# A change to a kernel

A Trainium2 kernel in Tile for eight cores. Each change is traced through the code before it is run; then its result is given, and at the end why.

## The inputs

From the reference program:

~~~python
kernel_name = 'mk_adaln_d1_jaxref_r4_15fa87'
_drawn_inputs = setup_float32
def setup_float32(seed: int=0):
    np.random.seed(seed)
    _w = jnp.asarray
    def _L0_attn_setup():
        import jax, jax.numpy as jnp
        import numpy as np
        import math
        B, L, D, H = (32, 128, 1024, 32)
        HD = D // H
        key = jax.random.key(0)
        ks = jax.random.split(key, 9)
        s = 1.0 / math.sqrt(D)
        return {'x': jax.random.normal(ks[0], (B, L, D), jnp.float32), 'Wq': jax.random.normal(ks[1], (D, D), jnp.float32) * s, 'bq': jax.random.normal(ks[2], (D,), jnp.float32) * s, 'Wk': jax.random.normal(ks[3], (D, D), jnp.float32) * s, 'bk': jax.random.normal(ks[4], (D,), jnp.float32) * s, 'Wv': jax.random.normal(ks[5], (D, D), jnp.float32) * s, 'bv': jax.random.normal(ks[6], (D,), jnp.float32) * s, 'Wo': jax.random.normal(ks[7], (D, D), jnp.float32) * s, 'bo': jax.random.normal(ks[8], (D,), jnp.float32) * s}
    _L0_attn_in = _L0_attn_setup()
    def _L0_ffn_setup():
        import jax, jax.numpy as jnp
        import numpy as np
        LORA_SCALE = 16.0 / jnp.sqrt(16.0)
        TOP_K = 2
        key = jax.random.key(0)
        k1, k2, k3, k4 = jax.random.split(key, 4)
        B_, S, D, O, E, R = (4, 512, 1024, 1024, 4, 16)
        x = jax.random.normal(k1, (B_, S, D), dtype=jnp.float32)
        router_w = jax.random.normal(k2, (E, D), dtype=jnp.float32) * 0.02
        A = jax.random.normal(k3, (E, R, D), dtype=jnp.float32) * 0.02
        B = jax.random.normal(k4, (O,), dtype=jnp.float32)
        B = jax.random.normal(k4, (E, O, R), dtype=jnp.float32) * 0.02
        return {'x': x, 'router_w': router_w, 'A': A, 'B': B}
    _L0_ffn_in = _L0_ffn_setup()
    _L0_c = _w((lambda *s: np.random.randn(*s).astype(np.float32) * 0.05)(4, 1024))
    _L0_wmod = _w((lambda *s: np.random.randn(*s).astype(np.float32) * 0.05)(1024, 6 * 1024) * 1024 ** (-0.5))
    _d = {'L0_attn_x': _L0_attn_in['x'], 'L0_attn_Wq': _L0_attn_in['Wq'], 'L0_attn_bq': _L0_attn_in['bq'], 'L0_attn_Wk': _L0_attn_in['Wk'], 'L0_attn_bk': _L0_attn_in['bk'], 'L0_attn_Wv': _L0_attn_in['Wv'], 'L0_attn_bv': _L0_attn_in['bv'], 'L0_attn_Wo': _L0_attn_in['Wo'], 'L0_attn_bo': _L0_attn_in['bo'], 'L0_ffn_router_w': _L0_ffn_in['router_w'], 'L0_ffn_A': _L0_ffn_in['A'], 'L0_ffn_B': _L0_ffn_in['B'], 'L0_c': _L0_c, 'L0_wmod': _L0_wmod}
    _x0 = _d['L0_attn_x']
    _d['L0_attn_x'] = jax.random.normal(jax.random.fold_in(jax.random.key(0), 1), (4, 1024, 1024), dtype=_x0.dtype)
    del _x0
    return _d
def setup_float32(seed=0):
    import zlib
    import numpy as np
    out = dict(_drawn_inputs(seed))
    spreads = {}
    factors = {'L0_attn_bq': 61.738, 'L0_attn_bk': 64.0, 'L0_attn_bv': 6.779, 'L0_attn_bo': 7.477}
    for name, (base, spread) in spreads.items():
        noise = np.random.default_rng([zlib.crc32(name.encode()), seed]).standard_normal(out[name].shape)
        drawn = base * np.exp(spread * noise) if base else spread * noise
        out[name] = jnp.asarray(drawn.astype(out[name].dtype))
    for name, factor in factors.items():
        out[name] = (out[name] * factor).astype(out[name].dtype)
    return out
def setup_inputs():
    return {k: jnp.asarray(v).astype(jnp.bfloat16) for k, v in setup_float32(0).items()}
~~~

## The kernel

This version passes the check below.

~~~python
import concourse.bass as bass
from concourse import mybir
from concourse.masks import make_identity
A = mybir.AluOpType
AF = mybir.ActivationFunctionType
BF = mybir.dt.bfloat16
F32 = mybir.dt.float32
G8 = [list(range(8))]
def input_shard_spec():
    return {}
NC = 4
LORA_SCALE = 4.0
EPS = 1e-5
def kernel(tc, ins, outs):
    nc = tc.nc
    V, S, G, T, SY = nc.vector, nc.scalar, nc.gpsimd, nc.tensor, nc.sync
    x_in = ins["L0_attn_x"]
    out = outs[0]
    pid_s = SY.partition_id()
    half_s = SY.snap(pid_s % 2)
    batch_s = SY.snap(pid_s // 2)
    slot_s = SY.snap((pid_s // 2) * 2)
    pid_v = V.partition_id()
    slot_v = V.snap((pid_v // 2) * 2)
    half_v = V.snap((pid_v % 2) * 128)
    batch_v = V.snap(pid_v // 2)
    from contextlib import ExitStack
    with ExitStack() as st:
        E = st.enter_context
        const = E(tc.sbuf_pool(name="const", bufs=1))
        keep = E(tc.sbuf_pool(name="keep", bufs=1))
        work = E(tc.sbuf_pool(name="work", bufs=2))
        ppool = E(tc.sbuf_pool(name="ppool", bufs=5))
        small = E(tc.sbuf_pool(name="small", bufs=4))
        dram = E(tc.tile_pool(name="dram", bufs=1, space=bass.MemoryType.DRAM))
        psS = E(tc.psum_pool(name="psS", bufs=2))
        psA = E(tc.psum_pool(name="psA", bufs=2))
        psM = E(tc.psum_pool(name="psM", bufs=2))
        woT = keep.tile([128, 8, 8, 128], BF, name="woT")
        modall = const.tile([128, 8, 24], F32, name="modall")
        at_recv = {}
        for c in range(NC):
            for g in range(4):
                if c < NC - 1:
                    at_recv[c, g] = dram.tile([8, 128, 256], BF, name=f"atr{c}{g}")
                else:
                    at_recv[c, g] = keep.tile([128, 8, 256], BF, name=f"atr{c}{g}")
        o_recv = [dram.tile([8, 128, 1024], BF, name="or0")]
        o_recv += [keep.tile([128, 8, 1024], BF, name=f"or{c}") for c in (1, 2)]
        or3 = keep.tile([128, 2, 8, 512], BF, name="or3")
        shared = [modall[:], woT[:]] + [at_recv[c, g][:] for c in range(NC) for g in range(4)]
        shared += [o[:] for o in o_recv] + [or3[:, 0], or3[:, 1]]
        cc = E(tc.collective(replica_groups=G8, shared_outs=shared, sems=2 + 4 * NC + NC + 1))
        sem_mod = cc.sems[0]
        sem_at = {(c, g): cc.sems[1 + c * 4 + g] for c in range(NC) for g in range(4)}
        sem_wo = cc.sems[-1]
        sem_o = [cc.sems[1 + 4 * NC + c] for c in range(NC + 1)]
        E(tc.manual_schedule())
        S.preload_act_table_set("natural_log_exp_and_others")
        ident = const.tile([128, 128], BF, name="ident")
        make_identity(nc, ident[:])
        ones = const.tile([128, 128], BF, name="ones")
        V.memset(ones[:], 1.0)
        eps = const.tile([128, 1], F32, name="eps")
        V.memset(eps[:], EPS)
        c32 = const.tile([32, 128], BF, name="c32")
        SY.dma_start(out=c32[:], in_=ins["L0_c"].rearrange("b (k p) -> (b k) p", p=128))
        or1f = o_recv[1][:].rearrange("p a b -> p (a b)")
        or2f = o_recv[2][:].rearrange("p a b -> p (a b)")
        or3f = or3[:].rearrange("p n a b -> p (n a b)")
        wmod = or2f[:, 0:6144].rearrange("p (k n) -> p k n", k=8)
        ar_raw = or2f[0:68, 6144:7168]
        b_raw = or2f[:, 7168:7680].rearrange("p (o e r) -> p o e r", o=8, e=4)
        wraw = {"q": or1f[:, 0:4096], "k": or1f[:, 4096:8192], "v": or3f[:, 0:4096]}
        wraw = {nm: w.rearrange("p (m d) -> p m d", m=4) for nm, w in wraw.items()}
        wo_raw = or3f[:, 4096:5120]
        dg = or3f[:, 5120:6144].rearrange("p (o c) -> p o c", o=8)
        sbB = or3f[:, 6144:7168].rearrange("p (o c) -> p o c", o=8)
        xt = {}
        def load_x(c):
            xt[c] = work.tile([128, 2, 1024], BF, name="xt")
            SY.dma_start(out=xt[c][:], in_=x_in[bass.ds(batch_s, 1), c * 256:(c + 1) * 256, :].rearrange("o (t p) d -> p (o t) d", p=128))
        def load_w(nm):
            SY.dma_start(out=wraw[nm], in_=ins[f"L0_attn_W{nm}"][bass.ds(half_s * 512, 512), :].rearrange("(m p) d -> p m d", p=128))
        load_w("q")
        brow = const.tile([4, 128], BF, name="brow")
        SY.dma_start(out=brow[:], in_=ins["L0_attn_bq"][bass.ds(half_s * 512, 512)].rearrange("(k p) -> k p", p=128))
        bvrow = const.tile([1, 512], BF, name="bvrow")
        SY.dma_start(out=bvrow[:], in_=ins["L0_attn_bv"][bass.ds(half_s * 512, 512)][None, :])
        wmod_v = ins["L0_wmod"].rearrange("(k p) n -> p k n", p=128)
        for h in range(2):
            SY.dma_start(out=wmod[:, 4 * h:4 * h + 4], in_=wmod_v[:, 4 * h:4 * h + 4, bass.ds(pid_s * 768, 768)])
        load_x(0)
        wT = {nm: keep.tile([128, 8, 512], BF, name=f"w{nm}T") for nm in ("q", "k", "v")}
        ev = [0]
        def evac(dst, src):
            ev[0] += 1
            if ev[0] % 2:
                S.activation(dst, src, AF.Copy)
            else:
                V.tensor_copy(dst, src)
        def w_transpose(nm):
            for kk in range(2):
                p = psS.tile([128, 4, 512], BF, name="s", tag="s")
                for k4 in range(4):
                    for m in range(4):
                        T.transpose(p[:, k4, m * 128:(m + 1) * 128],
                                    wraw[nm][:, m, (kk * 4 + k4) * 128:(kk * 4 + k4 + 1) * 128], ident[:])
                for hh in range(2):
                    evac(wT[nm][:, kk * 4 + hh * 2:kk * 4 + hh * 2 + 2, :], p[:, hh * 2:hh * 2 + 2, :])
        pt = psM.tile([128, 512], BF, name="m", tag="m")
        cs = const.tile([32, 128], BF, name="cs")
        ce = const.tile([32, 128], F32, name="ce")
        S.activation(ce[:], c32[:], AF.Exp, scale=-1.0)
        V.tensor_scalar(ce[:], ce[:], 1.0, None, op0=A.add)
        V.reciprocal(ce[:], ce[:])
        V.tensor_tensor(cs[:], ce[:], c32[:], op=A.mult)
        T.transpose(pt[:, 0:32], cs[:], ident[0:32, 0:32])
        T.transpose(pt[:, 32:36], brow[:], ident[0:4, 0:4])
        sT = const.tile([128, 4, 8], BF, name="sT")
        V.tensor_copy(sT[:], pt[:, 0:32].rearrange("p (b k) -> p b k", b=4))
        bqT = const.tile([128, 4], F32, name="bqT")
        V.tensor_copy(bqT[:], pt[:, 32:36])
        bvB = const.tile([128, 512], F32, name="bvB")
        pb = psM.tile([128, 512], F32, name="m", tag="m")
        T.matmul(pb[:], lhsT=ones[0:1, :], rhs=bvrow[:], start=True, stop=True)
        V.tensor_copy(bvB[:], pb[:])
        w_transpose("q")
        pm = psM.tile([128, 6, 4], F32, name="m", tag="m")
        for j in range(6):
            for k in range(8):
                T.matmul(pm[:, j, :], lhsT=wmod[:, k, j * 128:(j + 1) * 128], rhs=sT[:, :, k],
                         start=(k == 0), stop=(k == 7))
        mods = const.tile([128, 24], F32, name="mods")
        V.tensor_copy(mods[:], pm[:].rearrange("p j b -> p (j b)"))
        inc = cc.remote_dma_broadcast_einops(modall[:], mods[:], remote_sem=sem_mod, repeat="R p c -> S p R c")
        cc.wait_inc(sem_mod, inc, acquire=[modall[:]])
        for nm in ("k", "v"):
            V.tensor_copy(wraw[nm][0:1, 0, 0:1], mods[0:1, 0:1])
            load_w(nm)
        borow = const.tile([1, 1024], BF, name="borow")
        def load_rest():
            SY.dma_start(out=wo_raw, in_=ins["L0_attn_Wo"][bass.ds(pid_s * 128, 128), :])
            SY.dma_start(out=borow[:], in_=ins["L0_attn_bo"][None, :])
            SY.dma_start(out=ar_raw[0:64], in_=ins["L0_ffn_A"].rearrange("e r d -> (e r) d"))
            SY.dma_start(out=ar_raw[64:68], in_=ins["L0_ffn_router_w"][:, :])
            for e in range(4):
                SY.dma_start(out=b_raw[:, :, e, :], in_=ins["L0_ffn_B"][e].rearrange("(o p) r -> p o r", p=128))
        load_x(1)
        xn = {}
        def layernorm(c):
            xn[c] = xt[c]
            mv = small.tile([128, 2, 2], F32, name="mv")
            rs = small.tile([128, 2], F32, name="rs")
            for t in range(2):
                stt = small.tile([128, 2, 6], F32, name="stt")
                for i in range(2):
                    V.bn_stats(stt[:, i, :], xt[c][:, t, i * 512:(i + 1) * 512])
                    yield 400
                V.bn_aggr(mv[:, t], stt[:])
            S.activation(rs[:], mv[:, :, 1], AF.Ln, bias=eps[:])
            S.activation(rs[:], rs[:], AF.Exp, scale=-0.5)
            yield 300
            for t in range(2):
                V.tensor_scalar(xn[c][:, t, :], xt[c][:, t, :], mv[:, t, 0:1], rs[:, t:t + 1], op0=A.subtract, op1=A.mult)
        for _ in layernorm(0):
            pass
        w_transpose("k")
        mrt = const.tile([128, 48], F32, name="mrt")
        mr = mrt[:]
        V.tensor_copy(mr.rearrange("p (r j) -> p r j", r=8).unsqueeze(1),
                      modall[:].rearrange("p r (j b) -> p b r j", b=4)[:, bass.ds(batch_v, 1)])
        sa, sb = mr[:, 0:8], mr[:, 24:32]
        ca1 = const.tile([128, 8], F32, name="ca1")
        V.tensor_scalar(ca1[:], mr[:, 8:16], 1.0, None, op0=A.add)
        hT = {}
        def make_hT(c):
            hT[c] = work.tile([128, 8, 256], BF, name="hT")
            for q in range(2):
                p = psM.tile([128, 4, 256], BF, name="m", tag="m")
                for k4 in range(4):
                    k = q * 4 + k4
                    for t in range(2):
                        T.transpose(p[:, k4, t * 128:(t + 1) * 128], xn[c][:, t, k * 128:(k + 1) * 128], ident[:])
                for k4 in range(4):
                    k = q * 4 + k4
                    V.tensor_scalar(hT[c][:, k, :], p[:, k4, :], ca1[:, k:k + 1], sa[:, k:k + 1], op0=A.mult, op1=A.add)
                yield 550
        qT = keep.tile([128, 4, 1024], BF, name="qT")
        kT = keep.tile([128, 4, 1024], BF, name="kT")
        v_sb = keep.tile([128, 8, 512], BF, name="v_sb")
        def proj_qk(c, m):
            cs_ = slice(c * 256, (c + 1) * 256)
            p = psM.tile([128, 2, 256], F32, name="m", tag="m")
            for i, nm in enumerate(("q", "k")):
                for k in range(8):
                    T.matmul(p[:, i, :], lhsT=wT[nm][:, k, m * 128:(m + 1) * 128], rhs=hT[c][:, k, :],
                             start=(k == 0), stop=(k == 7))
                    if k % 4 == 3:
                        yield 450
            V.tensor_scalar(qT[:, m, cs_], p[:, 0, :], bqT[:, m:m + 1], None, op0=A.add)
            V.tensor_copy(kT[:, m, cs_], p[:, 1, :])
        def proj_v(c, t):
            p = psM.tile([128, 512], F32, name="m", tag="m")
            for k in range(8):
                T.matmul(p[:], lhsT=hT[c][:, k, t * 128:(t + 1) * 128], rhs=wT["v"][:, k, :],
                         start=(k == 0), stop=(k == 7))
                if k % 2 == 1:
                    yield 450
            V.tensor_tensor(v_sb[:, c * 2 + t, :], p[:], bvB[:], op=A.add)
        scale = 32 ** -0.5
        fillers = []
        def fill(ns, until=None):
            while fillers and (until is not None or ns > 0):
                key, gen = fillers[0]
                try:
                    ns -= next(gen)
                except StopIteration:
                    fillers.pop(0)
                    if until is not None and key == until:
                        return
            return ns
        done = set()
        def need(key):
            if any(k == key for k, _ in fillers):
                fill(0, until=key)
        later = []
        def after(n, fn):
            later.append([n, fn])
        def tick():
            for item in list(later):
                item[0] -= 1
                if item[0] <= 0:
                    later.remove(item)
                    item[1]()
        accs = {}
        prev = [None]
        credit = [0]
        def av(c, g, i, ps_):
            if i == 0:
                accs[c, g] = psA.tile([128, 2, 256], F32, name="acc", tag="a")
            acc = accs[c, g]
            last = i == c
            if last:
                need(("v", c, 1))
            for kk in range(2):
                kb = 2 * i + kk
                if last and kk == 1:
                    pc, qs = slice(256, 384), slice(128, 256)
                else:
                    pc, qs = slice(kk * 256, kk * 256 + 256), slice(0, 256)
                for what in range(2):
                    for h in range(4):
                        lhs = v_sb[:, kb, g * 128 + h * 32:g * 128 + h * 32 + 32] if what == 0 else ones[:, 0:32]
                        T.matmul(acc[h * 32:h * 32 + 32, what, qs], lhsT=lhs, rhs=ps_[h // 2][:, h % 2, pc],
                                 start=(kb == 0 and what == 0), stop=(last and kk == 1), skip_group_check=True,
                                 tile_position=(0, h * 32))
            if last:
                after(1, lambda: normalize(c, g, acc))
        def normalize(c, g, acc):
            rl = work.tile([128, 256], F32, name="rl")
            S.activation(rl[:], acc[:, 1, :], AF.Ln)
            S.activation(rl[:], rl[:], AF.Exp, scale=-1.0)
            on = work.tile([128, 256], BF, name="on", bufs=3)
            V.tensor_tensor(on[:], acc[:, 0, :], rl[:], op=A.mult)
            def send():
                dst = at_recv[c, g]
                pat = "R p q -> S R p q" if c < NC - 1 else "R p q -> S p R q"
                n = cc.remote_dma_broadcast_einops(dst[:], on[:], remote_sem=sem_at[c, g], repeat=pat)
                cc.wait_inc(sem_at[c, g], n, acquire=[dst[:]])
            after(1, send)
        def period(c, g, i, rate, wide):
            if i == 0:
                need(("qk", c, g))
            q0 = c * 256
            sps = [psS.tile([128, 2, 512], F32, name="s", tag="s") for _ in range(2)]
            pts = [ppool.tile([128, 2, 512], BF, name="pt") for _ in range(2)]
            def s_mm(kk, h):
                kb = 2 * i + kk
                if i == c and kk == 1:
                    so, qs = slice(256, 384), slice(q0 + 128, q0 + 256)
                else:
                    so, qs = slice(kk * 256, kk * 256 + 256), slice(q0, q0 + 256)
                r = h * 32
                T.matmul(sps[h // 2][:, h % 2, so], lhsT=kT[r:r + 32, g, kb * 128:(kb + 1) * 128],
                         rhs=qT[r:r + 32, g, qs], start=True, stop=True, tile_position=(r, 0))
            def soft(hp):
                w = 512 if i < c else 384
                S.activation(pts[hp][:, :, 0:w], sps[hp][:, :, 0:w], AF.Exp, scale=scale)
                if i == c:
                    dv = pts[hp][:].rearrange("p h (b q) -> p h b q", b=2)[:, :, :, 0:128]
                    G.affine_select(out=dv, in_=dv, pattern=[[0, 2], [0, 2], [1, 128]], compare_op=A.is_ge,
                                    fill=0.0, base=0, channel_multiplier=-1)
            if wide:
                for kk in range(2):
                    for h in range(4):
                        s_mm(kk, h)
                soft(0)
                soft(1)
                tick()
                credit[0] = fill(credit[0] + rate) or 0
            else:
                for hp in range(2):
                    for kk in range(2):
                        for hh in range(2):
                            s_mm(kk, hp * 2 + hh)
                    soft(hp)
                    if hp == 0:
                        credit[0] = fill(credit[0] + rate) or 0
                tick()
            if prev[0] is not None:
                av(*prev[0])
            prev[0] = (c, g, i, pts)
        def attention(c, rate, wide):
            for g in range(4):
                for i in range(c + 1):
                    period(c, g, i, rate, wide)
        def run(*gens):
            for g_ in gens:
                for _ in g_:
                    pass
        def pre(c):
            yield from layernorm(c)
            yield from make_hT(c)
            if c + 2 < NC:
                load_x(c + 2)
        def add_qkv(c):
            fillers.append((("hT", c), pre(c)))
            fillers.append((("qk", c, 0), proj_qk(c, 0)))
            for t in range(2):
                fillers.append((("v", c, t), proj_v(c, t)))
            for m in range(1, 4):
                fillers.append((("qk", c, m), proj_qk(c, m)))
        cb1 = const.tile([128, 8], F32, name="cb1")
        gates = {}
        def make_gates():
            V.tensor_scalar(cb1[:], mr[:, 32:40], 1.0, None, op0=A.add)
            for nm, off, fac in (("a", 16, 1.0), ("b", 40, LORA_SCALE)):
                sg = const.tile([128, 8], F32, name=f"sg{nm}")
                ab = const.tile([128, 8], F32, name=f"ab{nm}")
                gv = mr[:, off:off + 8]
                V.tensor_scalar(sg[:], gv, 0.0, 2.0, op0=A.is_ge, op1=A.mult)
                V.tensor_scalar(sg[:], sg[:], -1.0, fac, op0=A.add, op1=A.mult)
                V.scalar_tensor_tensor(ab[:], gv, -1.0, gv, op0=A.mult, op1=A.max)
                V.scalar_tensor_tensor(ab[:], ab[:], 0.25, sg[:], op0=A.max, op1=A.mult)
                gates[nm] = ab
        gaB = const.tile([128, 1024], BF, name="gaB")
        def wo_share():
            p = psM.tile([128, 8, 128], BF, name="m", tag="m")
            for k in range(8):
                T.transpose(p[:, k, :], wo_raw[:, k * 128:(k + 1) * 128], ident[:])
            wo_mine = const.tile([128, 8, 128], BF, name="wo_mine")
            V.tensor_copy(wo_mine[:], p[:])
            n = cc.remote_dma_broadcast_einops(woT[:], wo_mine[:], remote_sem=sem_wo, repeat="R p k o -> S p R k o")
            cc.wait_inc(sem_wo, n, acquire=[woT[:]])
            yield 560
        def wo_scale():
            make_gates()
            yield 300
            for o in range(8):
                V.tensor_scalar(dg[:, o, :], ident[:], gates["a"][:, o:o + 1], None, op0=A.mult)
            for i in range(2):
                p = psM.tile([128, 512], F32, name="m", tag="m")
                for o in range(4):
                    T.matmul(p[:, o * 128:(o + 1) * 128], lhsT=ones[:], rhs=dg[:, i * 4 + o, :], start=True, stop=True)
                V.tensor_copy(gaB[:, i * 512:(i + 1) * 512], p[:])
            V.tensor_tensor(bo_b[:], borow[:], gaB[0:1, :], op=A.mult)
            yield 600
            for o in range(8):
                V.tensor_tensor(woT[:, o], woT[:, o],
                                gaB[:, o * 128:(o + 1) * 128].unsqueeze(1).to_broadcast([128, 8, 128]), op=A.mult)
                yield 300
        bo_b = const.tile([1, 1024], BF, name="bo_b")
        aT = const.tile([128, 8, 68], BF, name="aT")
        aTs = const.tile([128, 8, 68], BF, name="aTs")
        biasM = const.tile([128, 68], F32, name="biasM")
        bTs = const.tile([64, 1024], BF, name="bTs")
        def prep_ffn():
            p = psM.tile([128, 8, 68], BF, name="m", tag="m")
            for k in range(8):
                T.transpose(p[:, k, :], ar_raw[:, k * 128:(k + 1) * 128], ident[0:68, 0:68])
            V.tensor_copy(aT[:], p[:])
            for k in range(8):
                V.tensor_scalar(aTs[:, k, :], aT[:, k, :], cb1[:, k:k + 1], None, op0=A.mult)
                V.tensor_scalar(sbB[:, k, :], ones[:], sb[:, k:k + 1], None, op0=A.mult)
                yield 150
            p = psM.tile([128, 68], F32, name="m", tag="m")
            for k in range(8):
                T.matmul(p[:], lhsT=sbB[:, k, :], rhs=aT[:, k, :], start=(k == 0), stop=(k == 7))
            V.tensor_copy(biasM[:], p[:])
            bv_ = b_raw.rearrange("p o e r -> p o (e r)")
            for o in range(8):
                V.tensor_scalar(bv_[:, o, :], bv_[:, o, :], gates["b"][:, o:o + 1], None, op0=A.mult)
            yield 300
            p = psM.tile([64, 1024], BF, name="m", tag="m")
            for o in range(8):
                T.transpose(p[:, o * 128:(o + 1) * 128], bv_[:, o, :], ident[:])
            V.tensor_copy(bTs[:], p[:])
            yield 2000
        iota = const.tile([128, 4], F32, name="iota")
        for e in range(4):
            V.memset(iota[:, e:e + 1], float(e))
        l8s = []
        for i in range(2):
            l8 = const.tile([128, 8], F32, name=f"l8{i}")
            V.memset(l8[:], -3.0e38)
            l8s.append(l8)
        def post(c):
            if c < NC - 1:
                at = work.tile([128, 2, 4, 128], BF, name="at")
                for g in range(4):
                    SY.dma_start(out=at[:, :, g, :],
                                 in_=at_recv[c, g][bass.ds(slot_s, 2), :, bass.ds(half_s * 128, 128)].rearrange("r p q -> p r q"))
            else:
                at = work.tile([128, 2, 4, 128], BF, name="at")
                for g in range(4):
                    V.tensor_copy(at[:, :, g, :], at_recv[c, g][:, bass.ds(slot_v, 2), bass.ds(half_v, 128)])
            xo = work.tile([128, 1024], BF, name="xo")
            SY.dma_start(out=xo[:], in_=x_in.rearrange("b (c h p) d -> c b h p d", c=NC, h=2)[c][bass.ds(batch_s, 1), bass.ds(half_s, 1)].rearrange("a b p d -> p (a b d)"))
            yield 800
            x1 = work.tile([128, 1024], F32, name="x1", bufs=1)
            stt = small.tile([128, 2, 6], F32, name="stt")
            for n in range(2):
                p = psM.tile([128, 512], F32, name="m", tag="m")
                T.matmul(p[:], lhsT=ones[0:1, :], rhs=bo_b[:, n * 512:(n + 1) * 512], start=True, stop=False)
                for i, (g, j) in enumerate([(g, j) for g in range(4) for j in range(2)]):
                    T.matmul(p[:], lhsT=at[:, j, g, :], rhs=woT[:, n * 4:n * 4 + 4, j * 4 + g, :],
                             start=False, stop=(i == 7))
                    if i % 2 == 1:
                        yield 430
                V.tensor_tensor(x1[:, n * 512:(n + 1) * 512], p[:], xo[:, n * 512:(n + 1) * 512], op=A.add)
                V.bn_stats(stt[:, n, :], x1[:, n * 512:(n + 1) * 512])
            mv = small.tile([128, 2], F32, name="mv")
            V.bn_aggr(mv[:], stt[:])
            yield 500
            rs = small.tile([128, 1], F32, name="rs1")
            S.activation(rs[:], mv[:, 1:2], AF.Ln, bias=eps[:])
            S.activation(rs[:], rs[:], AF.Exp, scale=-0.5)
            x2 = work.tile([128, 1024], BF, name="x2", bufs=1)
            V.tensor_scalar(x2[:], x1[:], mv[:, 0:1], rs[:], op0=A.subtract, op1=A.mult)
            yield 800
            p = psM.tile([128, 8, 128], BF, name="m", tag="m")
            for k in range(8):
                T.transpose(p[:, k, :], x2[:, k * 128:(k + 1) * 128], ident[:])
            h2T = work.tile([128, 8, 128], BF, name="h2T", bufs=1)
            V.tensor_copy(h2T[:], p[:])
            yield 600
            p = psM.tile([128, 68], F32, name="m", tag="m")
            for k in range(8):
                T.matmul(p[:], lhsT=h2T[:, k, :], rhs=aTs[:, k, :], start=(k == 0), stop=(k == 7))
            yield 300
            mid = small.tile([128, 64], F32, name="mid")
            l8 = l8s[c % 2]
            V.tensor_tensor(l8[:, 0:4], p[:, 64:68], biasM[:, 64:68], op=A.add)
            V.tensor_tensor(mid[:], p[:, 0:64], biasM[:, 0:64], op=A.add)
            mx = small.tile([128, 8], F32, name="mx")
            ix = small.tile([128, 8], mybir.dt.uint32, name="ix")
            V.max(mx[:], l8[:])
            V.max_index(ix[:], mx[:], l8[:])
            ixf = small.tile([128, 2], F32, name="ixf")
            V.tensor_copy(ixf[:], ix[:, 0:2])
            nm = small.tile([128, 1], F32, name="nm")
            V.tensor_scalar(nm[:], mx[:, 0:1], -1.0, None, op0=A.mult)
            yield 500
            ex = small.tile([128, 4], F32, name="ex")
            S.activation(ex[:], l8[:, 0:4], AF.Exp, bias=nm[:])
            k1 = small.tile([128, 4], F32, name="k1")
            V.tensor_scalar(k1[:], iota[:], ixf[:, 0:1], None, op0=A.is_equal)
            V.scalar_tensor_tensor(k1[:], iota[:], ixf[:, 1:2], k1[:], op0=A.is_equal, op1=A.add)
            gs = small.tile([128, 1], F32, name="gs")
            V.tensor_tensor(k1[:], k1[:], ex[:], op=A.mult)
            V.reduce_sum(gs[:], k1[:], axis=mybir.AxisListType.X)
            V.reciprocal(gs[:], gs[:])
            V.tensor_scalar(k1[:], k1[:], gs[:], None, op0=A.mult)
            gm = small.tile([128, 4, 16], BF, name="gm")
            V.tensor_tensor(gm[:], mid[:].rearrange("p (e r) -> p e r", e=4), k1[:].unsqueeze(2).to_broadcast([128, 4, 16]), op=A.mult)
            yield 700
            p = psM.tile([64, 128], BF, name="m", tag="m")
            T.transpose(p[:], gm[:].rearrange("p e r -> p (e r)"), ident[:])
            gmT = small.tile([64, 128], BF, name="gmT")
            V.tensor_copy(gmT[:], p[:])
            yield 300
            ot = work.tile([128, 1024], BF, name="ot", bufs=1)
            for n in range(2):
                p = psM.tile([128, 512], F32, name="m", tag="m")
                T.matmul(p[:], lhsT=gmT[:], rhs=bTs[:, n * 512:(n + 1) * 512], start=True, stop=True)
                V.tensor_tensor(ot[:, n * 512:(n + 1) * 512], p[:], x1[:, n * 512:(n + 1) * 512], op=A.add)
            yield 500
            ov = out.rearrange("b (c h p) d -> c b h p d", c=NC, h=2)[c]
            if c < NC - 1:
                dst = o_recv[c]
                pat = "R p q -> S R p q" if c < 1 else "R p q -> S p R q"
                n = cc.remote_dma_broadcast_einops(dst[:], ot[:], remote_sem=sem_o[c], repeat=pat)
                cc.wait_inc(sem_o[c], n, acquire=[dst[:]])
                after(4, lambda: store(c, ov, dst))
            else:
                for n in range(2):
                    dst = or3[:, n]
                    k = cc.remote_dma_broadcast_einops(dst, ot[:, n * 512:(n + 1) * 512], remote_sem=sem_o[c + n],
                                                       repeat="R p q -> S p R q")
                    cc.wait_inc(sem_o[c + n], k, acquire=[dst])
                    for i in range(4):
                        SY.dma_start(out=ov[i, :, :, n * 512:(n + 1) * 512].rearrange("h p d -> p h d"),
                                     in_=dst[:, 2 * i:2 * i + 2, :])
        def store(c, ov, dst):
                if c < 1:
                    SY.dma_start(out=ov, in_=dst[:].rearrange("(b h) p d -> b h p d", h=2))
                else:
                    for i in range(4):
                        SY.dma_start(out=ov[i].rearrange("h p d -> p h d"), in_=dst[:, 2 * i:2 * i + 2, :])
        for _ in make_hT(0):
            pass
        run(proj_qk(0, 0))
        w_transpose("v")
        run(proj_v(0, 0), proj_v(0, 1))
        load_x(2)
        load_rest()
        for m in range(1, 4):
            fillers.append((("qk", 0, m), proj_qk(0, m)))
        for c in range(1, NC):
            add_qkv(c)
            if c == 1:
                fillers.append((("wo",), wo_share()))
            if c == 2:
                fillers += [(("wos",), wo_scale()), (("ffn",), prep_ffn()), (("post", 0), post(0))]
        attention(0, 2500, True)
        attention(1, 2000, True)
        attention(2, 1700, True)
        fillers += [(("post", c), post(c)) for c in (1, 2)]
        attention(3, 1300, False)
        av(*prev[0])
        for _ in range(3):
            tick()
        need(("post", 2))
        while later:
            tick()
        run(post(3))
        while later:
            tick()
~~~

## The check

Each version is built for the chip and then run in the instruction-level simulator with its race detector on. The run must end, and the outputs must be finite and agree with the reference within bounds. A version can fail by a data race, a semaphore race, a deadlock, NaN or inf, wrong values, a read of memory that it has not written, or a refusal by the build. The simulator fills memory that was never written with NaN and refuses most reads of bytes that still belong to an earlier tile. Tile gives a tile its slot at its first write; tiles of one tag take their slots in the order in which the code first writes them, while other ready work may be reordered; a deadlock over slots is found when the kernel is built.

## Change 1, to the kernel above

~~~diff
--- before.py
+++ after.py
@@ -156,11 +156,11 @@
                 stt = small.tile([128, 2, 6], F32, name="stt")
                 for i in range(2):
                     V.bn_stats(stt[:, i, :], xt[c][:, t, i * 512:(i + 1) * 512])
-                    yield 400
                 V.bn_aggr(mv[:, t], stt[:])
+                yield 0
             S.activation(rs[:], mv[:, :, 1], AF.Ln, bias=eps[:])
             S.activation(rs[:], rs[:], AF.Exp, scale=-0.5)
-            yield 300
+            yield 0
             for t in range(2):
                 V.tensor_scalar(xn[c][:, t, :], xt[c][:, t, :], mv[:, t, 0:1], rs[:, t:t + 1], op0=A.subtract, op1=A.mult)
         for _ in layernorm(0):
@@ -233,6 +233,16 @@
                 if item[0] <= 0:
                     later.remove(item)
                     item[1]()
+        sides = []
+        starts = {}
+        def side_step():
+            ns = 0
+            for gen in list(sides):
+                try:
+                    ns += next(gen)
+                except StopIteration:
+                    sides.remove(gen)
+            return ns
         accs = {}
         prev = [None]
         credit = [0]
@@ -298,7 +308,7 @@
                 soft(0)
                 soft(1)
                 tick()
-                credit[0] = fill(credit[0] + rate) or 0
+                credit[0] = fill(credit[0] + rate - side_step()) or 0
             else:
                 for hp in range(2):
                     for kk in range(2):
@@ -306,7 +316,7 @@
                             s_mm(kk, hp * 2 + hh)
                     soft(hp)
                     if hp == 0:
-                        credit[0] = fill(credit[0] + rate) or 0
+                        credit[0] = fill(credit[0] + rate - side_step()) or 0
                 tick()
             if prev[0] is not None:
                 av(*prev[0])
@@ -314,16 +324,21 @@
         def attention(c, rate, wide):
             for g in range(4):
                 for i in range(c + 1):
+                    sides.extend(starts.get((c, g * (c + 1) + i), ()))
                     period(c, g, i, rate, wide)
         def run(*gens):
             for g_ in gens:
                 for _ in g_:
                     pass
+        norms = {}
         def pre(c):
-            yield from layernorm(c)
+            for _ in norms[c]:
+                pass
             yield from make_hT(c)
-            if c + 2 < NC:
+            if c + 2 < NC and c > 0:
                 load_x(c + 2)
+                norms[c + 2] = layernorm(c + 2)
+                sides.append(norms[c + 2])
         def add_qkv(c):
             fillers.append((("hT", c), pre(c)))
             fillers.append((("qk", c, 0), proj_qk(c, 0)))
@@ -356,9 +371,10 @@
             yield 560
         def wo_scale():
             make_gates()
-            yield 300
+            yield 0
             for o in range(8):
                 V.tensor_scalar(dg[:, o, :], ident[:], gates["a"][:, o:o + 1], None, op0=A.mult)
+            yield 0
             for i in range(2):
                 p = psM.tile([128, 512], F32, name="m", tag="m")
                 for o in range(4):
@@ -369,7 +385,8 @@
             for o in range(8):
                 V.tensor_tensor(woT[:, o], woT[:, o],
                                 gaB[:, o * 128:(o + 1) * 128].unsqueeze(1).to_broadcast([128, 8, 128]), op=A.mult)
-                yield 300
+                if o % 2:
+                    yield 0
         bo_b = const.tile([1, 1024], BF, name="bo_b")
         aT = const.tile([128, 8, 68], BF, name="aT")
         aTs = const.tile([128, 8, 68], BF, name="aTs")
@@ -380,23 +397,26 @@
             for k in range(8):
                 T.transpose(p[:, k, :], ar_raw[:, k * 128:(k + 1) * 128], ident[0:68, 0:68])
             V.tensor_copy(aT[:], p[:])
+            yield 700
             for k in range(8):
                 V.tensor_scalar(aTs[:, k, :], aT[:, k, :], cb1[:, k:k + 1], None, op0=A.mult)
                 V.tensor_scalar(sbB[:, k, :], ones[:], sb[:, k:k + 1], None, op0=A.mult)
-                yield 150
+                if k % 4 == 3:
+                    yield 0
             p = psM.tile([128, 68], F32, name="m", tag="m")
             for k in range(8):
                 T.matmul(p[:], lhsT=sbB[:, k, :], rhs=aT[:, k, :], start=(k == 0), stop=(k == 7))
             V.tensor_copy(biasM[:], p[:])
+            yield 300
             bv_ = b_raw.rearrange("p o e r -> p o (e r)")
             for o in range(8):
                 V.tensor_scalar(bv_[:, o, :], bv_[:, o, :], gates["b"][:, o:o + 1], None, op0=A.mult)
-            yield 300
+            yield 0
             p = psM.tile([64, 1024], BF, name="m", tag="m")
             for o in range(8):
                 T.transpose(p[:, o * 128:(o + 1) * 128], bv_[:, o, :], ident[:])
             V.tensor_copy(bTs[:], p[:])
-            yield 2000
+            yield 700
         iota = const.tile([128, 4], F32, name="iota")
         for e in range(4):
             V.memset(iota[:, e:e + 1], float(e))
@@ -405,19 +425,23 @@
             l8 = const.tile([128, 8], F32, name=f"l8{i}")
             V.memset(l8[:], -3.0e38)
             l8s.append(l8)
+        xo = {}
+        def load_xo(c):
+            xo[c] = work.tile([128, 1024], BF, name="xo")
+            SY.dma_start(out=xo[c][:], in_=x_in.rearrange("b (c h p) d -> c b h p d", c=NC, h=2)[c][bass.ds(batch_s, 1), bass.ds(half_s, 1)].rearrange("a b p d -> p (a b d)"))
         def post(c):
+            at = work.tile([128, 2, 4, 128], BF, name="at")
             if c < NC - 1:
-                at = work.tile([128, 2, 4, 128], BF, name="at")
                 for g in range(4):
                     SY.dma_start(out=at[:, :, g, :],
                                  in_=at_recv[c, g][bass.ds(slot_s, 2), :, bass.ds(half_s * 128, 128)].rearrange("r p q -> p r q"))
             else:
-                at = work.tile([128, 2, 4, 128], BF, name="at")
                 for g in range(4):
                     V.tensor_copy(at[:, :, g, :], at_recv[c, g][:, bass.ds(slot_v, 2), bass.ds(half_v, 128)])
-            xo = work.tile([128, 1024], BF, name="xo")
-            SY.dma_start(out=xo[:], in_=x_in.rearrange("b (c h p) d -> c b h p d", c=NC, h=2)[c][bass.ds(batch_s, 1), bass.ds(half_s, 1)].rearrange("a b p d -> p (a b d)"))
-            yield 800
+            if c + 1 < NC:
+                load_xo(c + 1)
+            yield 0
+            yield 0
             x1 = work.tile([128, 1024], F32, name="x1", bufs=1)
             stt = small.tile([128, 2, 6], F32, name="stt")
             for n in range(2):
@@ -426,13 +450,11 @@
                 for i, (g, j) in enumerate([(g, j) for g in range(4) for j in range(2)]):
                     T.matmul(p[:], lhsT=at[:, j, g, :], rhs=woT[:, n * 4:n * 4 + 4, j * 4 + g, :],
                              start=False, stop=(i == 7))
-                    if i % 2 == 1:
-                        yield 430
-                V.tensor_tensor(x1[:, n * 512:(n + 1) * 512], p[:], xo[:, n * 512:(n + 1) * 512], op=A.add)
+                V.tensor_tensor(x1[:, n * 512:(n + 1) * 512], p[:], xo[c][:, n * 512:(n + 1) * 512], op=A.add)
                 V.bn_stats(stt[:, n, :], x1[:, n * 512:(n + 1) * 512])
+                yield 2300
             mv = small.tile([128, 2], F32, name="mv")
             V.bn_aggr(mv[:], stt[:])
-            yield 500
             rs = small.tile([128, 1], F32, name="rs1")
             S.activation(rs[:], mv[:, 1:2], AF.Ln, bias=eps[:])
             S.activation(rs[:], rs[:], AF.Exp, scale=-0.5)
@@ -510,29 +532,34 @@
                         SY.dma_start(out=ov[i].rearrange("h p d -> p h d"), in_=dst[:, 2 * i:2 * i + 2, :])
         for _ in make_hT(0):
             pass
+        load_x(2)
         run(proj_qk(0, 0))
         w_transpose("v")
-        run(proj_v(0, 0), proj_v(0, 1))
-        load_x(2)
+        norms[1] = layernorm(1)
+        run(proj_v(0, 0), norms[1], proj_v(0, 1))
+        norms[2] = layernorm(2)
         load_rest()
+        load_xo(0)
         for m in range(1, 4):
             fillers.append((("qk", 0, m), proj_qk(0, m)))
         for c in range(1, NC):
             add_qkv(c)
-            if c == 1:
-                fillers.append((("wo",), wo_share()))
-            if c == 2:
-                fillers += [(("wos",), wo_scale()), (("ffn",), prep_ffn()), (("post", 0), post(0))]
-        attention(0, 2500, True)
-        attention(1, 2000, True)
-        attention(2, 1700, True)
-        fillers += [(("post", c), post(c)) for c in (1, 2)]
-        attention(3, 1300, False)
+        starts[0, 1] = [norms[2]]
+        starts[0, 2] = [wo_share()]
+        starts[1, 1] = [wo_scale()]
+        starts[1, 3] = [prep_ffn()]
+        starts[2, 0] = [post(0)]
+        starts[2, 6] = [post(1)]
+        starts[3, 4] = [post(2)]
+        attention(0, 3500, True)
+        attention(1, 2300, True)
+        attention(2, 2000, True)
+        attention(3, 1500, False)
         av(*prev[0])
         for _ in range(3):
             tick()
-        need(("post", 2))
-        while later:
+        while sides:
+            side_step()
             tick()
         run(post(3))
         while later:
~~~

### Trace

1. The diff in order.
   - `layernorm`: yields move and become 0. Tiles `mv`, `rs`, `stt` (`small`, 4 buffers); writes `xt` in place.
   - `sides`, `starts`, `side_step`: every generator in `sides` is advanced one step per call.
   - `period`: `side_step()` is subtracted from the fill budget, once per period in both branches.
   - `attention`: `starts[(c, g*(c+1)+i)]` is appended to `sides`.
   - `pre`: drains `norms[c]`; `load_x(c+2)` only for c=1, with `norms[3]` put on `sides`.
   - `wo_scale`, `prep_ffn`: other yields; psM tag `m`, `dg`, `woT`, `aT`, `aTs`, `sbB`, `biasM`, `bTs`.
   - `load_xo`, `post`: `xo` becomes a dictionary loaded one chunk ahead (`work`, 2 buffers); yields change; `x1`, `x2`, `h2T`, `ot` keep `bufs=1`.
   - Driver: `load_x(2)` is earlier; `norms[1]` runs between the two `proj_v`; sides start at (0,1), (0,2), (1,1), (1,3), (2,0), (2,6), (3,4); new rates; the tail drains `sides`.

2. `xt` has two slots (`work`, bufs=2). `load_x(2)` now follows `for _ in make_hT(0): pass`, whose transposes are the last reads of `xt[0]`. `load_x(3)` follows `yield from make_hT(c)` with c=1, the last reader of `xt[1]`. `norms[1]` reads `xt[1]`, loaded before `layernorm(0)`. `norms[2]` is a generator whose body first runs at period (0,1), after `load_x(2)`. Each slot's previous reader is written before its new writer.

3. Can `norms[c]` be run twice, or re-entered? `pre(c)` exhausts it inside `fill`, and `fill` is called after `side_step()` has returned. A later `next` on it raises StopIteration, and `sides.remove(gen)` handles that. `norms[3]` is set when `pre(1)` ends, and `pre(3)` comes later in `fillers`. This closes.

4. `side_step` runs once per period: 4, 8, 12 and 16 periods for c = 0 to 3. `wo_share` begins at (0,2): transposes, `wo_mine`, broadcast and `wait_inc` on `sem_wo`; it ends at (0,3). The order of send and wait inside it is unchanged, and all cores trace the same code.
   `wo_scale` from (1,1): gates at (1,1), `dg` at (1,2), `gaB` and `bo_b` at (1,3), `woT` pairs at (1,4), (1,5), (1,6), (1,7). `woT` is completely scaled before chunk 2.
   `prep_ffn` from (1,3): `aT` at (1,3), `aTs`/`sbB` at (1,4) and (1,5), `biasM` at (1,6), `bv_` at (1,7), `bTs` at (2,0). `cb1` and `gates["b"]` exist from (1,1). Every name has its writer first.

5. Does `post(0)` read `at_recv[0, g]` before its receive is traced? `av(0,3,0)` is called in period (1,0); `after(1, normalize)` fires at the tick of (1,1) and `send` at (1,2). `post(0)` starts at (2,0). For `post(1)`, `av(1,3,1)` is called in (2,0) and sent at (2,2); the start is (2,6). For `post(2)`, the send is at (3,2) and the start at (3,4). All receives come first.

6. `xo`: `load_xo(0)` is in the prologue, `load_xo(1)` in step 1 of `post(0)`, `load_xo(2)` in step 1 of `post(1)` at (2,6). The slot of `xo[0]` is last read by the n=1 addition of `post(0)`, the fourth step, at (2,3). That is before (2,6), so two buffers suffice here.

7. Steps of `post`, by its yields after the change:
   - 1: `at`, `load_xo`, `yield 0`
   - 2: `yield 0`
   - 3: n=0 matmuls, write of `x1[:, 0:512]`, `yield 2300`
   - 4: n=1, `yield 2300`
   - 5: `x2`, `yield 800`
   - 6: `h2T`, `yield 600`
   - 7: router matmuls, `yield 300`
   - 8: `l8`, `mid`, `yield 500`
   - 9: `gm`, `yield 700`
   - 10: `gmT`, `yield 300`
   - 11: `ot`, reading `x1`, `yield 500`
   - 12: broadcast.

   For `post(0)` step s falls in period (2, s−1). For `post(1)` it falls in (2, s+5), until s=7 at (3,0).

8. psM tag `m` has two slots. Only one filler is ever partial, and it holds one tile. Among sides, only `post` keeps a psM tile across a yield, between steps 7 and 8. For `post(0)` that is (2,6) to (2,7); `post(1)` is then in steps 1 and 2 and takes none. Taken alone, two open tiles fit.

9. Do the `bufs=1` tiles of two posts overlap? `x1 = work.tile([128, 1024], F32, name="x1", bufs=1)` is one slot. `post(0)` writes it at (2,2) and reads it last in step 11, `V.tensor_tensor(ot[...], p[:], x1[...])`, at (2,10). `post(1)` first writes its own `x1` in step 3, at (2,8). So the second tile wants the slot two periods before the code writes the first tile's last read. Before the change, `post(1)` followed `post(0)` in `fillers`, one generator at a time, and the overlap could not arise.

10. Is the wait satisfiable? In code order, VectorE meets `V.tensor_tensor(x1[:, 0:512], ...)` of `post(1)` at (2,8), and it must wait for the release of the old `x1`. That release needs the `ot` additions of (2,10), which are also VectorE instructions, later in the same queue. The Trainium skill describes VectorE's queue as strict FIFO, so an earlier instruction that waits is not passed by a later one. The cycle closes on one engine.

11. Could reordering of ready work free it? Suppose steps 9 and 10 of `post(0)` proceed. At (2,8) the n=0 PSUM tile of `post(1)` takes one `m` slot, and its only reader is the blocked write of `x1`. At (2,9), after step 10 of `post(0)`, the n=1 tile of `post(1)` comes next among the side tiles; its reader also writes the same `x1`. Both `m` slots are then held. The `ot` matmul tiles of step 11 come later in the tag's order and find no slot, so the last read of the old `x1` cannot run. A filler's tile before these does not help, since it only takes and returns a slot. The cycle stands under reordering too.

12. Remaining single-buffer tiles: `x2` of `post(0)` is used in steps 5 and 6, (2,4) and (2,5); `post(1)` writes it at (2,10). `h2T` of `post(0)` is last read at (2,6); the next write is at (2,11). `ot` of `post(0)` is sent at (2,11); the next write is at (3,4). `post(2)` writes `x1` at (3,6), after `post(1)` has read it at (3,4). Only `x1` between `post(0)` and `post(1)` collides. `l8s` alternates by `c % 2`, and its uses do not cross.

13. Weighing: the other moved reads have their writers first and their slots fit. The `x1` overlap depends only on the period counts and yields, not on credit or timing, so it holds on every schedule. It is a slot wait that cannot be met, so a slot deadlock is expected, found at the build.

Verdict before the run: it deadlocks (chance of passing: 4 in 100).

### Result

The version deadlocked.

~~~text
concourse.bass_interp.DeadlockException: Deadlock detected!
Tile x1_1826 (needed by I-1838, InstTensorTensor from kernel.py::453) is waiting for a slot of tag 'x1' (without tag= or offset=, a tile's tag is its name) of pool 'work' (bufs=1); all of that tag's slots are held by x1_1500.
Tile m_1870 (needed by I-1871, InstMatmult from kernel.py::501) is waiting for a slot of tag 'm' (without tag= or offset=, a tile's tag is its name) of pool 'psM' (bufs=2); all of that tag's slots are held by m_1766, m_1828.
If the tiles on a line above must be live at the same time, raise bufs= for their tag or give some of them another tag.
Core 0, ins I-1839, InstBNStats from kernel.py::454 deadlocked waiting for instruction I-1838, InstTensorTensor from kernel.py::453 to complete in instruction I-1839
Core 0, ins I-1873, InstTensorCopy from kernel.py::503 deadlocked waiting for instruction I-1871, InstMatmult from kernel.py::501 to complete in instruction I-1873
Core 0, ins I-1873, InstTensorCopy from kernel.py::503 deadlocked waiting for instruction I-1839, InstBNStats from kernel.py::454 to start in instruction I-1873
Core 0, ins I-1875, InstMatmult from kernel.py::449 deadlocked waiting for instruction I-1871, InstMatmult from kernel.py::501 to start in instruction I-1875
Core 0, ins I-1876, InstMatmult from kernel.py::451 deadlocked waiting for instruction I-1871, InstMatmult from kernel.py::501 to start in instruction I-1876
Core 0, ins I-1876, InstMatmult from kernel.py::451 deadlocked waiting for instruction I-1875, InstMatmult from kernel.py::449 to start in instruction I-1876
Core 0, ins I-1877, InstMatmult from kernel.py::451 deadlocked waiting for instruction I-1871, InstMatmult from kernel.py::501 to start in instruction I-1877
Core 0, ins I-1877, InstMatmult from kernel.py::451 deadlocked waiting for instruction I-1876, InstMatmult from kernel.py::451 to start in instruction I-1877
[cut]
~~~

## Trying a fix

Step 9 names this fault: x1_1826, `post(1)`'s tile needed by I-1838, waits for the single slot held by x1_1500, `post(0)`'s tile. The `m` wait follows from it, since m_1828 likely awaits that blocked addition. The overlap needs a second `x1` slot.

~~~diff
--- before.py
+++ after.py
@@ -443,5 +443,5 @@
             yield 0
             yield 0
-            x1 = work.tile([128, 1024], F32, name="x1", bufs=1)
+            x1 = work.tile([128, 1024], F32, name="x1", bufs=2)
             stt = small.tile([128, 2, 6], F32, name="stt")
             for n in range(2):
~~~

Two slots let `post(1)` write at (2,8) while `post(0)` reads until (2,10); `post(2)` writes at (3,6), after both. The addition then frees its `m` tile, leaving a partial filler at most one. The cost is 4096 bytes per partition on roughly 183000, below 208 KiB. `x2`, `h2T` and `ot` do not overlap. A second fault hidden by the build's deadlock, such as a race, is the remaining risk, and looks small. Chance of passing: 88 in 100.

The patched version passed the check.

The run confirms that the second slot clears the deadlock and that no other fault the check looks for was hidden behind it; the patched version was not run on a chip. The patch cures the fault and keeps every overlap, for 4096 more bytes per partition. The try's "roughly 183000" is too low: the printed SBUF tiles come to about 202000 bytes per partition before the patch and about 206000 after it, still below the limit of about 208 KiB.

"The overlap needs a second `x1` slot" is too strong. With one slot, starting `post(1)` at (2,8) would put its first write of `x1` in (2,10). `side_step` advances `post(0)` first there, so the last reads of the old tile are written before it. The reads of `post(1)` would end in (3,6), again just before the write of `post(2)` in the same call. A start at (2,9) would not do by itself, since `post(1)` would then read `x1` until (3,7), after that write at (3,6). The later start was not run, and it would give up part of the overlap.

## Why change 1 failed

By the check's slot order and the message, a tile waits for a slot until the holder is released, which depends on all of the holder's accesses; here the remaining ones come later on the same queues. Before the change `fillers` ran `post(0)`, `post(1)` and `post(2)` one after another, and that order protected the single buffer.

On a chip. The build stops while the instructions are being ordered, so no program exists and nothing reaches a chip.

The trace in hindsight. The forecast before the first run was right, by the right cause; steps 7 and 9 decided it, and the period counts (2,8) and (2,10) recount correctly.

Step 11 errs in its details. "Suppose steps 9 and 10 of `post(0)` proceed": step 10 does not, since its transpose, I-1871 at line 501, is the instruction short of an `m` slot. "Both `m` slots are then held" by the n=0 and n=1 tiles: one holder is `m_1766`, which comes before `x1_1826`. "It only takes and returns a slot": a filler suspended between yields keeps its tile, which is likely what `m_1766` is. At (2,8) the side steps cost 2300 + 700 against a rate of 2000, so unless credit was left over the filler was not advanced.

The patched version changes only the `x1` line, and its pass bears out step 12: `x2`, `h2T` and `ot` can stay single-buffered.

To carry over. When sequential generators are interleaved by period, count, for each tag with n buffers, how many earlier instances have their last use after an instance's first write: if n do, that write may find no free slot. Within one period, use the order in which the generators are advanced. Include PSUM tiles held by suspended fillers.
